# A change to a kernel

A Trainium2 kernel in raw Bass. Each change is traced through the code before it is run; then its result is given, and at the end why.

## The inputs

From the reference program:

~~~python
kernel_name = 'mk_xattn_ffn_d1_seqx_r8_c1ec95'
~~~

The reference program's inputs, by name, type and shape:

~~~text
x: float32 [32, 64, 256]
ctx_1024: float32 [32, 64, 128]
fside_BxSx2_0: float32 [32, 64, 2]
L0_xattn_Wq: float32 [256, 256]
L0_xattn_Wkv: float32 [128, 512]
L0_xattn_Wout: float32 [256, 256]
L0_xattn_bout: float32 [256]
L0_ffn_gate_weight: float32 [64, 256]
L0_ffn_gate_up_proj: float32 [64, 192, 256]
L0_ffn_down_proj: float32 [64, 256, 96]
~~~

## The kernel

This version passes the check below. Parts that the changes do not touch are left out, as marked.

~~~python
import math
import numpy as np
import concourse.bass as bass
from concourse import mybir
from contextlib import ExitStack
F32 = mybir.dt.float32
BF16 = mybir.dt.bfloat16
I32 = mybir.dt.int32
U32 = mybir.dt.uint32
ALU = mybir.AluOpType
ACT = mybir.ActivationFunctionType
AX = mybir.AxisListType
P = 128
BATCH, SEQ, DIM, CTX = 32, 64, 256, 128
HEADS, HD = 32, 8
EXPERTS, INNER, TOPK = 64, 96, 4
TOKENS = BATCH * SEQ
TILES = TOKENS // P
GROUPS = 4
HG = HEADS // GROUPS
PAIRS = HEADS // 2
PPG = PAIRS // GROUPS
EPS = 1e-5
SCALE = 1.0 / math.sqrt(HD)
TWO_PI = 2.0 * math.pi
ROW = DIM + 4
COL_DEST, COL_W, COL_EXP = DIM, DIM + 1, DIM + 2
BLOCKS = TOKENS * TOPK // P + EXPERTS
BG = 2
NG = 8
ROUND = BG * NG
NB = 8
C_ID, C_HM, C_IOTA, C_DEST, C_TRI, C_END = 0, 128, 136, 200, 204, 332
class Chain:
    def __init__(self, eng, sem, base=0):
        self.eng, self.sem, self.base, self.n = eng, sem, base, 0
    def after(self, instruction):
        self.n += 1
        instruction.then_inc(self.sem, 1)
    def sync(self):
        self.eng.wait_ge(self.sem, self.base + self.n)
def reached(eng, sem, value):
    if not isinstance(value, int) or value > 0:
        eng.wait_ge(sem, value)
def build(nc, x_d, ctxT_d, pos_d, wq_d, wk_d, wv_d, wo_d, bout_d, gate_d, gu_d, w2_d, const_d, blank_d, out_d):
    rows_d = nc.dram_tensor("rows_d", [BLOCKS * P, ROW], F32, kind="Internal").ap()
    res_d = nc.dram_tensor("res_d", [TOKENS * TOPK, DIM], F32, kind="Internal").ap()
    res_tok = res_d.rearrange("(t k) d -> t k d", k=TOPK)
    ctx = ExitStack()
    with ctx:
        def sb(name, shape, dt=F32):
            return ctx.enter_context(nc.sbuf_tensor(name, shape, dt))
        def sem(name):
            return ctx.enter_context(nc.semaphore(name))
        gu_sb = sb("gu_sb", [P, EXPERTS, 2, 2 * INNER])
# ... lines 56 to 62 left out
        blank = sb("blank", [P, ROW])
        ident = const[:, C_ID:C_ID + P]
# ... lines 65 to 68 left out
        ones_e = sb("ones_e", [P, EXPERTS])
# ... lines 70 to 73 left out
        trig = sb("trig", [P, 2, TILES, 4])
        nsin = sb("nsin", [P, TILES, 4])
        x_all = sb("x_all", [P, TILES, DIM])
        shared = sb("shared", [P, 8320])
        used = [0, 0]
        def part(phase, *dims):
            n = int(np.prod(dims))
            view = shared[:, used[phase - 1]:used[phase - 1] + n]
            used[phase - 1] += n
            names = "abcdef"[:len(dims)]
            return view.rearrange(f"p ({' '.join(names)}) -> p {' '.join(names)}", **dict(zip(names, dims)))
# ... lines 85 to 87 left out
        ve1 = sb("ve1", [P, 1])
        rstd1 = sb("rstd1", [P, 1])
        shift1 = sb("shift1", [P, 1])
        xhat = sb("xhat", [P, DIM])
        xhT = sb("xhT", [P, 2, P])
        k_sb = sb("k_sb", [P, DIM])
        k_cos = sb("k_cos", [P, DIM])
        k_sin = sb("k_sin", [P, DIM])
        k_rot = sb("k_rot", [P, DIM])
        q_sb = sb("q_sb", [P, DIM])
        q_cos = sb("q_cos", [P, DIM])
        q_sin = sb("q_sin", [P, DIM])
        q_rot = sb("q_rot", [P, DIM])
        q_diag = part(1, 2, GROUPS, P)
        k_mask = part(1, 2, GROUPS, HG, SEQ)
        v_pair = part(1, 2, 2, PAIRS, 2, HD + 1)
# ... lines 104 to 130 left out
        count = sb("count", [P, EXPERTS])
        room = sb("room", [P, EXPERTS])
        base = sb("base", [P, EXPERTS])
        base_room = sb("base_room", [P, EXPERTS])
        last = sb("last", [P, 1])
        rank = sb("rank", [P, EXPERTS])
        opens = sb("opens", [P, EXPERTS])
        newest = sb("newest", [P, EXPERTS])
        step_b = sb("step_b", [P, EXPERTS])
        spill = sb("spill", [P, EXPERTS])
        spill_b = sb("spill_b", [P, EXPERTS])
# ... lines 142 to 145 left out
        slot_k = sb("slot_k", [P, TOPK])
        slot_i = sb("slot_i", [P, 2, TOPK], I32)
        dest = sb("dest", [P, TOPK])
        xb = part(2, NG, BG, ROW)
        yb = part(2, NB, DIM)
        w2_sb = part(2, NB, DIM)[0:INNER]
        xbT = sb("xbT", [P, 2, 2, P])
        silu = sb("silu", [P, 2, INNER])
        hid = sb("hid", [P, 2, INNER])
        hidT = sb("hidT", [INNER, 2, P])
        NRES = 4
# ... lines 157 to 160 left out
        bank = [ctx.enter_context(nc.psum_tensor(f"bank{i}", [P, 512], F32)) for i in range(8)]
# ... lines 162 to 164 left out
        RANK = 256 + EXPERTS
        pp_xT, pp_gu, pp_hT, pp_y = bank[0:2], bank[2:4], bank[4:6], bank[6:8]
# ... lines 167 to 172 left out
        gu_in = sem("gu_in")
# ... lines 174 to 192 left out
        scattered = [sem(f"scattered{p}") for p in range(2)]
        dve_step = sem("dve_step")
        passed = sem("passed")
        xb_in = [sem(f"xb_in{n}") for n in range(NG)]
        w2_in = [sem(f"w2_in{n}") for n in range(NB)]
        xbT_done = sem("xbT_done"); xbT_ready = sem("xbT_ready"); gu_done = sem("gu_done")
        silu_ready = sem("silu_ready"); hid_ready = sem("hid_ready"); hT_done = sem("hT_done")
        hidT_ready = sem("hidT_ready"); y_done = sem("y_done"); yb_ready = sem("yb_ready")
        y_scattered = [sem(f"y_scattered{n}") for n in range(NB)]
# ... lines 202 to 204 left out
        def factors(i):
            cos = trig[:, 1, bass.ds(i, 1), :].unsqueeze(3).to_broadcast([P, HEADS, 4, 2])
            return (cos, nsin[:, bass.ds(i, 1), :].to_broadcast([P, HEADS, 4]),
                    trig[:, 0, bass.ds(i, 1), :].to_broadcast([P, HEADS, 4]))
        def alone(eng):
            eng.sem_inc(passed, 1)
        INIT = BLOCKS // 8
        GU_STEP = EXPERTS // 8
        def pipeline(eng, step, total=None, full=0):
            def stages(i):
                on = {"L"} if i + 1 < TILES else set()
                return on | {name for lag, name in enumerate("ABVMRE") if 0 <= i - lag < TILES}
            def run(i, p, half, on, base):
                if total is None:
                    return step(i, p, half, on)
                return step(i, p, half, on, base)
            everything = set("LABVMRE")
            for i in range(5):
                n = run(i, i % 2, i // 2, stages(i), total)
                total = total + n if total is not None else None
            start = total
            with eng.Fori(2, TILES // 2 - 1) as twos:
                base = None if start is None else twos * (2 * full) + (start - 4 * full)
                n = run(twos * 2 + 1, 1, twos, everything, base)
                m = run(twos * 2 + 2, 0, twos + 1, everything, None if start is None else base + full)
                assert start is None or (n == full and m == full), (n, m)
            total = None if start is None else start + full * (TILES - 6)
            for i in range(TILES - 1, TILES + 5):
                n = run(i, i % 2, i // 2, stages(i), total)
                total = total + n if total is not None else None
        block = ctx.enter_context(nc.Block())
        @block.sync
        def _(sp):
# ... lines 238 to 248 left out
            sp.dma_start(gate_sb[:], gate_d).then_inc(later_in, 16)
            sp.dma_start(blank[:], blank_d).then_inc(later_in, 16)
            sp.dma_start(x_all[:, 2:TILES], tiles[:, 2:TILES]).then_inc(rest_in, 16)
            sp.wait_ge(later_in, 16 * 4)
            view = rows_d.rearrange("(b p) c -> p b c", p=P)
            for k in range(8):
                reached(sp, kv_done, k // 2 + 1)
                sp.dma_start(view[:, k * INIT:(k + 1) * INIT, :],
                             blank[:].unsqueeze(1).to_broadcast([P, INIT, ROW])).then_inc(blank_rows, 16)
            for k in range(8):
                sp.wait_ge(kv_done, k + 5)
                r = slice(k * GU_STEP, (k + 1) * GU_STEP)
                sp.dma_start(gu_sb[:, r], gu_d[:, r]).then_inc(gu_in, 16)
            for p in range(2):
                sp.wait_ge(scattered[p], 16 * TOPK * TILES // 2)
            loads = rows_d.rearrange("(g j p) c -> g p j c", p=P, j=BG)
            def load_rows(rnd, n):
                if not isinstance(rnd, int) or rnd > 0:
                    for j in range(BG):
                        u = n * BG + j
                        sp.wait_ge(y_scattered[u % NB], ((rnd - 1) * (ROUND // NB) + u // NB + 1) * 16)
                sp.dma_start(xb[:, n], loads[bass.ds(rnd * NG + n, 1)].rearrange("g p j c -> (g p) j c")).then_inc(xb_in[n], 16)
            def load_down(rnd, n):
                sp.wait_ge(xb_in[n], (rnd + 1) * 16)
                alone(sp)
                for j in range(BG):
                    u = n * BG + j
                    e = sp.value_load(xb[0:1, n, j, COL_EXP:COL_EXP + 1].bitcast(I32), min_val=0, max_val=EXPERTS - 1)
                    reached(sp, y_done, rnd * ROUND + (u - NB + 1))
                    sp.dma_start(w2_sb[:, u % NB, :], w2_d[bass.ds(e, 1)].rearrange("e i d -> (e i) d")).then_inc(w2_in[u % NB], 16)
            AHEAD = 2
            for n in range(AHEAD):
                load_rows(0, n)
            for n in range(NG - AHEAD):
                load_rows(0, n + AHEAD)
                load_down(0, n)
            with sp.Fori(1, BLOCKS // ROUND) as rnd:
                for n in range(NG):
                    load_rows(rnd, n)
                    if n < AHEAD:
                        load_down(rnd - 1, n + NG - AHEAD)
                    else:
                        load_down(rnd, n - AHEAD)
            for n in range(NG - AHEAD, NG):
                load_down(BLOCKS // ROUND - 1, n)
            for n in range(NB):
                sp.wait_ge(y_scattered[n], BLOCKS // NB * 16)
            def load_results(i, j):
                reached(sp, fin_ready, i - NRES + 1)
                sp.dma_start(res[:, j], res_tok[bass.ds(i * P, P)]).then_inc(res_in[j], 16)
            for j in range(NRES):
                load_results(j, j)
# ... lines 301 to 305 left out
        def _(pool):
            g = nc.gpsimd
            g.memset(neg_half[:], -0.5).then_inc(consts_ready, 1)
            g.memset(ones_e[:], 1.0).then_inc(consts_ready, 1)
            g.memset(ones_bf[:], 1.0).then_inc(consts_ready, 1)
            g.memset(q_diag[:], 0.0).then_inc(consts_ready, 1)
            g.memset(v_pair[:], 0.0).then_inc(consts_ready, 1)
            pool.wait_ge(consts_ready, 5)
            for h in range(2):
                r = slice(h * SEQ, (h + 1) * SEQ)
                g.memset(v_pair[r, :, :, :, h, HD:HD + 1].rearrange("p s b n o -> p (s b n) o"), 1.0).then_inc(consts_ready, 1)
            def rstd(var, out, ready, n, done):
                pool.wait_ge(ready, n)
                g.tensor_tensor(out[:], var[:], neg_half[:], ALU.pow).then_inc(done, 1)
            def rotate(i, src, cos_part, sin_part, out, parts_ready, ready):
                alone(pool)
                cos, sin_e, sin_o = factors(i)
                s, c, o = (x[:].rearrange("p (h c two) -> p h c two", c=4, two=2) for x in (src, cos_part, sin_part))
                g.tensor_tensor(c, s, cos, ALU.mult)
                g.tensor_tensor(o[:, :, :, 0], s[:, :, :, 1], sin_e, ALU.mult)
                g.tensor_tensor(o[:, :, :, 1], s[:, :, :, 0], sin_o, ALU.mult).then_inc(parts_ready, 1)
                pool.wait_ge(parts_ready, i + 1)
                g.tensor_tensor(out[:], cos_part[:], sin_part[:], ALU.add).then_inc(ready, 1)
            def dispatch(q, ks):
                for k in ks:
                    g.indirect_dma_start(rows_d, bass.IndirectOffsetOnAxis(ap=slot_i[:, q, k:k + 1], axis=0),
                                         rows[:, q, k, :], None).then_inc(scattered[q], 16)
            def step(i, p, half, on):
# ... lines 334 to 355 left out
                if "A" in on:
                    if isinstance(i, int) and i == 0:
                        pool.wait_ge(later_in, 16 * 4)
                    pool.wait_ge(xhat_ready, i + 1)
                    tile = x_all[:, bass.ds(i, 1), :].rearrange("p o d -> p (o d)")
                    g.tensor_tensor(tile, tile, bout_sb[:], ALU.add).then_inc(bias_added, 1)
                if "R" in on:
                    pool.wait_ge(rank_read, i - 3)
                    g.tensor_tensor(slot_e[:], rank[:], base[:], ALU.add).then_inc(slot_e_ready, 1)
                    pool.wait_ge(step_ready, i - 3)
                    g.tensor_tensor(open_b[:], step_b[:], opens[:], ALU.mult).then_inc(open_ready, 1)
                    pool.wait_ge(open_ready, i - 3)
                    pool.wait_ge(slot_e_ready, i - 3)
                    g.tensor_tensor(base[:], base[:], open_b[:], ALU.add).then_inc(base_moved, 1)
                    pool.wait_ge(base_moved, i - 3)
                    g.tensor_tensor(base_room[:], base[:], room[:], ALU.add).then_inc(base_ready, 1)
                if isinstance(i, int) and i == 4:
                    pool.wait_ge(blank_rows, 16 * 8)
            pool.wait_ge(consts_ready, 7)
            rstd(ve1, rstd1, var1_ready, 1, rstd1_ready)
            pool.wait_ge(dve_const, 7)
            pipeline(pool, step)
            with pool.Fori(0, BLOCKS // ROUND) as rnd:
                for u in range(ROUND):
                    pool.wait_ge(yb_ready, rnd * ROUND + (u + 1))
                    alone(pool)
                    g.indirect_dma_start(
                        res_d, bass.IndirectOffsetOnAxis(ap=xb[:, u // BG, u % BG, COL_DEST:COL_DEST + 1].bitcast(I32), axis=0),
                        yb[:, u % NB, :], None, bounds_check=TOKENS * TOPK - 1, oob_is_err=False).then_inc(y_scattered[u % NB], 16)
        @block.scalar
        def _(act):
            a = nc.scalar
            def kmask_part(i, p, hs):
                for h in hs:
                    m = a.activation(k_mask[:, p, :, h, :], ps_kv[:, 0:256].rearrange("p (g k) -> p g k", g=GROUPS),
                                     ACT.Copy, scale=hmask[:, h:h + 1])
                return m
            def exp_group(i, g):
                n = i * GROUPS + g
                act.wait_ge(t_done, n + 1)
                reached(act, av_done, n - 1)
                a.activation(probT[:, g % 2].rearrange("p j q -> p (j q)"), ps_t[g % 2][:], ACT.Exp,
                             scale=SCALE).then_inc(prob_ready, 1)
            def turned_x(i):
                act.wait_ge(xT_done, i + 1)
                reached(act, q_done, i)
                a.copy(xhT[:].rearrange("p c t -> p (c t)"), ps_q[:, 0:256]).then_inc(xhT_ready, 1)
            def normed(out, x, rstd_, shift_):
                return a.activation(out, x, ACT.Identity, scale=rstd_[:, 0:1], bias=shift_[:, 0:1])
            def x_tile(i):
                return x_all[:, bass.ds(i, 1), :].rearrange("p o d -> p (o d)")
            def step(i, p, half, on):
                q = 1 - p
                if "L" in on:
# ... lines 410 to 468 left out
                if "V" in on:
                    act.wait_ge(aT_done, i - 1)
                    reached(act, wo_done, i - 2)
                    a.copy(attnT[:].rearrange("p c t -> p (c t)"), ps_c[:, 0:256]).then_inc(attnT_ready, 1)
                if "A" in on:
                    kmask_part(i, p, range(4, 5))
# ... lines 475 to 485 left out
            act.wait_ge(shift1_ready, 1)
            normed(xhat[:], x_tile(0), rstd1, shift1).then_inc(xhat_ready, 1)
            act.wait_ge(angles_ready, 1)
            a.activation(trig[:], ang[:], ACT.Sin).then_inc(trig_ready, 1)
            act.wait_ge(const_in, 16)
            act.wait_ge(consts_ready, 7)
            a.activation(expl[:, 0:1], neg_half[:], ACT.Exp).then_inc(passed, 1)
            turned_x(0)
            pipeline(act, step)
            def silu_block(b, u, rnd):
                p = u % 2
                act.wait_ge(gu_done, b + 1)
                reached(act, hid_ready, b - 1)
                a.activation(silu[:, p, :], pp_gu[p][:, 0:INNER], ACT.Silu).then_inc(silu_ready, 1)
            def hidT_block(b, u, rnd):
                p = u % 2
                act.wait_ge(hT_done, b + 1)
                reached(act, y_done, b - 1)
                a.copy(hidT[:, p, :], pp_hT[p][0:INNER, 0:P]).then_inc(hidT_ready, 1)
            def weigh_block(b, u, rnd):
                act.wait_ge(y_done, b + 1)
                reached(act, y_scattered[u % NB], (rnd * (ROUND // NB) + u // NB) * 16)
                a.activation(yb[:, u % NB, :], pp_y[u % 2][:, 0:DIM], ACT.Copy,
                             scale=xb[:, u // BG, u % BG, COL_W:COL_W + 1]).then_inc(yb_ready, 1)
            beats2(act, {1: silu_block, 2: hidT_block,
                         3: weigh_block})
            def store(i, j):
                act.wait_ge(fin_ready, i + 1)
                act.dma_start(out_d[bass.ds(i * P, P), :], fin[:, j, :]).then_inc(fin_out[j], 16)
            for j in range(NRES):
                store(j, j)
# ... lines 517 to 523 left out
        def _(dve):
# ... lines 525 to 530 left out
            first.sync()
            v.tensor_scalar(ve1[:], mv1[:, 1:2], EPS, None, ALU.add).then_inc(var1_ready, 1)
            prep = Chain(dve, dve_const)
            def link(instruction):
                prep.after(instruction)
                prep.sync()
# ... lines 537 to 541 left out
            dve.wait_ge(rstd1_ready, 1)
            v.scalar_tensor_tensor(shift1[:], mv1[:, 0:1], -1.0, rstd1[:], ALU.mult, ALU.mult).then_inc(shift1_ready, 1)
            link(v.tensor_scalar(ang[:, 1], ang[:, 0], math.pi / 2, None, ALU.add))
            NEAREST = 1.5 * 2.0 ** 23
            HI = 6.28125
# ... lines 547 to 549 left out
            link(v.scalar_tensor_tensor(ang[:], turns[:], -(TWO_PI - HI), ang[:], ALU.mult, ALU.add))
            v.tensor_scalar(ang[:], ang[:], 3.1415925, -3.1415925, ALU.min, ALU.max).then_inc(angles_ready, 1)
            dve.wait_ge(const_in, 16)
            v.tensor_copy(tri[:], const[:, C_TRI:C_TRI + P])
            v.tensor_copy(dest[:], const[:, C_DEST:C_DEST + TOPK])
            v.memset(count[:], 0.0)
            v.memset(room[:], 0.0)
            v.memset(base[:], 0.0)
            v.memset(base_room[:], 0.0)
            v.memset(last[:], -1.0)
            v.memset(rows[:, :, :, COL_EXP + 1:ROW], 0.0)
            dve.wait_ge(trig_ready, 1)
            link(v.tensor_scalar(nsin[:], trig[:, 0], -1.0, None, ALU.mult))
            dve.wait_ge(consts_ready, 7)
            def scores_of(g):
                return ps_s[g % 2][:].rearrange("p (h k) -> p h k", h=HG)
            def group_max(i, g):
                dve.wait_ge(s_done, i * GROUPS + g + 1)
                v.tensor_reduce(mx[:, g % 2, :], scores_of(g), AX.X, ALU.max).then_inc(max_ready, 1)
            def group_shift(i, g):
                n = i * GROUPS + g
                dve.wait_ge(max_ready, n + 1)
                reached(dve, t_done, n - 1)
                v.tensor_tensor(shifted[:, g % 2, :].rearrange("p (h k) -> p h k", h=HG), scores_of(g),
                                mx[:, g % 2, :].unsqueeze(2).to_broadcast([P, HG, SEQ]),
                                ALU.subtract).then_inc(shifted_ready, 1)
            def x_tile(i):
                return x_all[:, bass.ds(i, 1), :].rearrange("p o d -> p (o d)")
            def step(i, p, half, on, base_n):
                ch = Chain(dve, dve_step, base_n)
                def link(x):
                    ch.after(x)
                    ch.sync()
                B, V, M, R, L = (x in on for x in "BVMRL")
# ... lines 584 to 657 left out
                if V:
                    dve.wait_ge(rsum_ready, i - 1)
                    reached(dve, aT_done, i - 2)
                    v.tensor_tensor(attn[:].rearrange("p (h d) -> p h d", d=HD), o_view[:, :, 0:HD],
                                    rsum[:].unsqueeze(2).to_broadcast([P, HEADS, HD]), ALU.mult).then_inc(attn_ready, 1)
                if B:
                    group_max(i - 1, 2)
                if R:
                    dve.wait_ge(rank_done, i - 3)
                    v.tensor_tensor(rank[:], ps_c[:, RANK:RANK + EXPERTS], count[:], ALU.add)
                    v.tensor_tensor(count[:], ps_c[:, RANK + EXPERTS:RANK + 2 * EXPERTS], count[:], ALU.add).then_inc(rank_read, 1)
                if M:
                    dve.wait_ge(router_done, i - 2)
                    v.tensor_reduce(nmx[:], ps_c[:, 256:256 + EXPERTS], AX.X, ALU.max, negate=True).then_inc(nmx_ready, 1)
                if B:
                    group_shift(i - 1, 2)
                if R:
                    dve.wait_ge(rank_read, i - 3)
                    reached(dve, base_ready, i - 4)
                    ch.after(v.tensor_tensor(opens[:], count[:], room[:], ALU.is_gt))
                    ch.after(v.tensor_tensor(spill[:], rank[:], room[:], ALU.is_ge))
                if B:
                    group_max(i - 1, 3)
                if R:
                    ch.sync()
                    ch.after(v.tensor_tensor_scan(newest[:], ones_e[:], opens[:], last[:, 0:1], ALU.mult, ALU.add))
                    dve.wait_ge(rowvals_ready, i - 3)
                    v.tensor_scalar(rows[:, p, :, COL_W], top8[:, 0:TOPK], rwsum[:, 0:1], None, ALU.mult)
                if B:
                    group_shift(i - 1, 3)
                if R:
                    ch.sync()
                    ch.after(v.scalar_tensor_tensor(step_b[:], newest[:], float(P), base_room[:], ALU.mult, ALU.subtract))
                    v.scalar_tensor_tensor(room[:], opens[:], float(P), room[:], ALU.mult, ALU.add).then_inc(step_ready, 1)
                    v.tensor_copy(last[:], newest[:, EXPERTS - 1:EXPERTS])
                    ch.sync()
                    ch.after(v.tensor_tensor(spill_b[:], spill[:], step_b[:], ALU.mult))
                    ch.after(v.tensor_copy(rows[:, p, :, COL_DEST].bitcast(I32), dest[:]))
                    v.tensor_copy(rows[:, p, :, COL_EXP].bitcast(I32), idx8[:, 0:TOPK])
                    ch.sync()
# ... lines 698 to 703 left out
                    if not isinstance(i, int) or i >= 6:
                        dve.wait_ge(scattered[p], 16 * TOPK * (half + -2))
                    v.tensor_copy(slot_i[:, p, :], slot_k[:]).then_inc(slot_ready, 1)
                return ch.n
            pipeline(dve, step, first.n, CHAIN_FULL)
            def xbT_block(b, u, rnd):
                p = u % 2
                dve.wait_ge(xbT_done, b + 1)
                reached(dve, gu_done, b - 1)
                v.tensor_copy(xbT[:, p].rearrange("p c t -> p (c t)"), pp_xT[p][:, 0:DIM]).then_inc(xbT_ready, 1)
            def hid_block(b, u, rnd):
                p = u % 2
                dve.wait_ge(silu_ready, b + 1)
                reached(dve, hT_done, b - 1)
                v.tensor_tensor(hid[:, p, :], pp_gu[p][:, INNER:2 * INNER], silu[:, p, :], ALU.mult).then_inc(hid_ready, 1)
            beats2(dve, {0: xbT_block, 1: hid_block})
            def finish(i, j, k):
                dve.wait_ge(res_in[j], (k + 1) * 16)
                if not isinstance(i, int):
                    dve.wait_ge(fin_out[j], k * 16)
                v.tensor_reduce(fin[:, j, :], res[:, j].rearrange("p k d -> p d k"), AX.X, ALU.add).then_inc(sum_ready, 1)
                dve.wait_ge(sum_ready, i + 1)
                v.tensor_tensor(fin[:, j, :], fin[:, j, :], x_tile(i), ALU.add).then_inc(fin_ready, 1)
            for j in range(NRES):
                finish(j, j, 0)
# ... lines 729 to 733 left out
        def _(pe):
            t = nc.tensor
            def mm(out, lhsT, rhs, start=True, stop=True):
                return t.matmul(out, lhsT, rhs, start=start, stop=stop)
            def two_transposes(ps, src):
                for c in range(2):
                    m = t.transpose(ps[:, c * P:(c + 1) * P], src[:, c * P:(c + 1) * P], ident)
                return m
            def project(ps, lhsT, w):
                for c in range(2):
                    m = mm(ps, lhsT[:, c, :], w[:, c, :], start=c == 0, stop=c == 1)
                return m
            def scores(i, p, g):
                n = i * GROUPS + g
                if g == 0:
                    pe.wait_ge(qdiag_ready, i + 1)
                    pe.wait_ge(kmask_ready, i + 1)
                reached(pe, shifted_ready, n - 1)
                mm(ps_s[g % 2][:], q_diag[:, p, g, :], k_mask[:, p, g].rearrange("p h k -> p (h k)")).then_inc(s_done, 1)
            def turn(i, g):
                n = i * GROUPS + g
                pe.wait_ge(shifted_ready, n + 1)
                reached(pe, prob_ready, n - 1)
                for j in range(PPG):
                    m = t.transpose(ps_t[g % 2][:, j * P:(j + 1) * P], shifted[:, g % 2, j * P:(j + 1) * P], ident)
                m.then_inc(t_done, 1)
# ... lines 760 to 773 left out
            def turn_x(i):
                pe.wait_ge(xhat_ready, i + 1)
                reached(pe, qdiag_ready, i)
                two_transposes(ps_q[:, 0:256], xhat).then_inc(xT_done, 1)
            def step(i, p, half, on):
# ... lines 779 to 825 left out
                if "V" in on:
                    pe.wait_ge(attn_ready, i - 1)
                    reached(pe, expl_ready, i - 2)
                    two_transposes(ps_c[:, 0:256], attn).then_inc(aT_done, 1)
                if "A" in on:
                    pe.wait_ge(q_ready, i + 1)
                    alone(pe)
                    two_transposes(ps_q, q_rot).then_inc(qT_done, 1)
                if "B" in on:
                    turn(i - 1, 2)
# ... lines 836 to 847 left out
            turn_x(0)
            pe.wait_ge(weights_in, 16 * 3)
            pipeline(pe, step)
            pe.wait_ge(gu_in, 16 * 8)
            pe.wait_ge(slot_ready, TILES)
            def turn_block(b, u, rnd):
                p = u % 2
                if u % BG == 0:
                    pe.wait_ge(xb_in[u // BG], (rnd + 1) * 16)
                reached(pe, xbT_ready, b - 1)
                two_transposes(pp_xT[p], xb[:, u // BG, u % BG]).then_inc(xbT_done, 1)
            def gate_up_block(b, u, rnd):
                p = u % 2
                e = pe.value_load(xb[0:1, u // BG, u % BG, COL_EXP:COL_EXP + 1].bitcast(I32), min_val=0, max_val=EXPERTS - 1)
                pe.wait_ge(xbT_ready, b + 1)
                reached(pe, hid_ready, b - 1)
                for c in range(2):
                    m = mm(pp_gu[p][:, 0:2 * INNER], xbT[:, p, c, :],
                           gu_sb[:, bass.ds(e, 1), c, :].rearrange("p e n -> p (e n)"), start=c == 0, stop=c == 1)
                m.then_inc(gu_done, 1)
            def turn_hidden(b, u, rnd):
                p = u % 2
                pe.wait_ge(hid_ready, b + 1)
                reached(pe, hidT_ready, b - 1)
                t.transpose(pp_hT[p][0:INNER, 0:P], hid[:, p, :], ident).then_inc(hT_done, 1)
            def down_block(b, u, rnd):
                j, p = u % NB, u % 2
                pe.wait_ge(hidT_ready, b + 1)
                pe.wait_ge(w2_in[j], (rnd * (ROUND // NB) + u // NB + 1) * 16)
                reached(pe, yb_ready, b - 1)
                mm(pp_y[p][:, 0:DIM], hidT[:, p, :], w2_sb[:, j, :]).then_inc(y_done, 1)
            beats2(pe, {0: turn_block, 1: gate_up_block, 2: turn_hidden, 3: down_block})
def beats2(eng, stages):
    U = ROUND
    def beat(rounds, u):
        for s in sorted(stages):
            if isinstance(rounds, int) and not 0 <= rounds * U + u - s < BLOCKS:
                continue
            stages[s](rounds * U + (u - s), (u - s) % U, rounds + (u - s) // U)
    for u in range(U):
        beat(0, u)
    with eng.Fori(1, BLOCKS // U) as rounds:
        for u in range(U):
            beat(rounds, u)
    for u in range(max(stages)):
        beat(BLOCKS // U, u)
CHAIN_FULL = 23
def kernel(x, ctx_1024, fside_BxSx2_0, L0_xattn_Wq, L0_xattn_Wkv, L0_xattn_Wout, L0_xattn_bout,
           L0_ffn_gate_weight, L0_ffn_gate_up_proj, L0_ffn_down_proj):
    import concourse.bacc as bacc
    from concourse.bass_utils import run_bass_kernel_spmd
    def lay(a):
        return np.ascontiguousarray(a)
    def chunks(w):
        return lay(np.asarray(w).reshape(2, P, -1).transpose(1, 0, 2))
    wkv = np.asarray(L0_xattn_Wkv)
    const = np.zeros((P, C_END), np.float32)
    const[:, C_ID:C_ID + P] = np.eye(P)
    const[:, C_HM:C_HM + HG] = (np.arange(P)[:, None] % SEQ) // HD == np.arange(HG)
    const[:, C_IOTA:C_IOTA + EXPERTS] = np.arange(EXPERTS)
    const[:, C_DEST:C_DEST + TOPK] = np.arange(P)[:, None] * TOPK + np.arange(TOPK)
    const[:, C_TRI:C_TRI + P] = np.arange(P)[:, None] < np.arange(P)
    blank = np.zeros((P, ROW), np.int32)
    blank[:, COL_DEST] = 1 << 20
    arrays = {
        "x": lay(np.asarray(x).reshape(TOKENS, DIM)),
        "ctxT": lay(np.asarray(ctx_1024).reshape(TOKENS, CTX).T),
        "pos": lay(np.asarray(fside_BxSx2_0).reshape(TOKENS, 2)),
        "wq": chunks(L0_xattn_Wq),
        "wk": lay(wkv[:, :DIM]),
        "wv": lay(wkv[:, DIM:].reshape(CTX, PAIRS, 2, HD).transpose(0, 2, 1, 3).reshape(CTX, 2, DIM // 2)),
        "wo": chunks(L0_xattn_Wout),
        "bout": lay(np.broadcast_to(np.asarray(L0_xattn_bout), (P, DIM))),
        "gate": chunks(np.asarray(L0_ffn_gate_weight).T),
        "gu": lay(np.asarray(L0_ffn_gate_up_proj).transpose(2, 0, 1).reshape(2, P, EXPERTS, 2 * INNER).transpose(1, 2, 0, 3)),
        "w2": lay(np.asarray(L0_ffn_down_proj).transpose(0, 2, 1)),
        "const": const,
        "blank": blank.view(np.float32),
    }
    nc = bacc.Bacc("TRN2", target_bir_lowering=False, num_devices=1)
    aps = [nc.dram_tensor(f"in_{n}", a.shape, mybir.dt.from_np(a.dtype), kind="ExternalInput").ap() for n, a in arrays.items()]
    out = nc.dram_tensor("out", [TOKENS, DIM], F32, kind="ExternalOutput").ap()
    build(nc, *aps, out)
    r = run_bass_kernel_spmd(nc, [{f"in_{n}": a for n, a in arrays.items()}], core_ids=[0])
    return r.results[0]["out"].reshape(BATCH, SEQ, DIM)
~~~

## The check

Each version is built for the chip and then run in the instruction-level simulator with its race detector on. The run must end, and the outputs must be finite and agree with the reference within bounds. A version can fail by a data race, a semaphore race, a deadlock, NaN or inf, wrong values, a read of memory that it has not written, or a refusal by the build. The simulator fills memory that was never written with NaN and refuses most reads of bytes that still belong to an earlier tile. The race detector takes semaphore waits and drains, with what follows from them, as order. Queue order serves between TensorE's matmuls and transposes, except in the row-tile case below; on another engine it does not order a compute instruction's write after an earlier compute instruction's read, whatever the distance. It also counts as data races, when nothing orders them, two engines on one PSUM bank and 32-partition quadrant, reads included; two matmuls from different row tiles of one tiling mode into one bank and quadrant; and two Pool instructions in which different Q7 cores both read or both write the same 16 partitions, the cores being counted from each operand's start partition. A wait on an engine's compute instruction covers its earlier compute instructions. Most reads of SBUF or PSUM bytes last written under another tensor's name are refused, padding included.

## Change 1, to the kernel above

~~~diff
--- before.py
+++ after.py
@@ -25,11 +25,13 @@
 TWO_PI = 2.0 * math.pi
 ROW = DIM + 4
 COL_DEST, COL_W, COL_EXP = DIM, DIM + 1, DIM + 2
-BLOCKS = TOKENS * TOPK // P + EXPERTS
-BG = 2
+HALF = P // 2
+SUBS = TOKENS * TOPK // HALF + EXPERTS
+BLOCKS = SUBS // 2
+DUOS = BLOCKS // 2
 NG = 8
-ROUND = BG * NG
 NB = 8
+NW = 4
 C_ID, C_HM, C_IOTA, C_DEST, C_TRI, C_END = 0, 128, 136, 200, 204, 332
 class Chain:
     def __init__(self, eng, sem, base=0):
@@ -74,7 +76,7 @@
         trig = sb("trig", [P, 2, TILES, 4])
         nsin = sb("nsin", [P, TILES, 4])
         x_all = sb("x_all", [P, TILES, DIM])
-        shared = sb("shared", [P, 8320])
+        shared = sb("shared", [P, 13440])
         used = [0, 0]
         def part(phase, *dims):
             n = int(np.prod(dims))
@@ -88,16 +90,16 @@
         ve1 = sb("ve1", [P, 1])
         rstd1 = sb("rstd1", [P, 1])
         shift1 = sb("shift1", [P, 1])
-        xhat = sb("xhat", [P, DIM])
-        xhT = sb("xhT", [P, 2, P])
-        k_sb = sb("k_sb", [P, DIM])
-        k_cos = sb("k_cos", [P, DIM])
-        k_sin = sb("k_sin", [P, DIM])
-        k_rot = sb("k_rot", [P, DIM])
-        q_sb = sb("q_sb", [P, DIM])
-        q_cos = sb("q_cos", [P, DIM])
-        q_sin = sb("q_sin", [P, DIM])
-        q_rot = sb("q_rot", [P, DIM])
+        xhat = part(1, DIM)
+        xhT = part(1, 2, P)
+        k_sb = part(1, DIM)
+        k_cos = part(1, DIM)
+        k_sin = part(1, DIM)
+        k_rot = part(1, DIM)
+        q_sb = part(1, DIM)
+        q_cos = part(1, DIM)
+        q_sin = part(1, DIM)
+        q_rot = part(1, DIM)
         q_diag = part(1, 2, GROUPS, P)
         k_mask = part(1, 2, GROUPS, HG, SEQ)
         v_pair = part(1, 2, 2, PAIRS, 2, HD + 1)
@@ -132,10 +134,11 @@
         room = sb("room", [P, EXPERTS])
         base = sb("base", [P, EXPERTS])
         base_room = sb("base_room", [P, EXPERTS])
-        last = sb("last", [P, 1])
         rank = sb("rank", [P, EXPERTS])
         opens = sb("opens", [P, EXPERTS])
-        newest = sb("newest", [P, EXPERTS])
+        more = sb("more", [P, EXPERTS])
+        new_n = sb("new_n", [P, EXPERTS])
+        first_new = sb("first_new", [P, EXPERTS + 1])
         step_b = sb("step_b", [P, EXPERTS])
         spill = sb("spill", [P, EXPERTS])
         spill_b = sb("spill_b", [P, EXPERTS])
@@ -146,9 +149,11 @@
         slot_k = sb("slot_k", [P, TOPK])
         slot_i = sb("slot_i", [P, 2, TOPK], I32)
         dest = sb("dest", [P, TOPK])
-        xb = part(2, NG, BG, ROW)
+        xb = part(2, NG, 2, ROW)
         yb = part(2, NB, DIM)
-        w2_sb = part(2, NB, DIM)[0:INNER]
+        w2_sb = part(2, NB, 2, DIM)[0:INNER]
+        gu_now = part(2, NW, 2, 4 * INNER)
+        ids = sb("ids", [1, SUBS], I32)
         xbT = sb("xbT", [P, 2, 2, P])
         silu = sb("silu", [P, 2, INNER])
         hid = sb("hid", [P, 2, INNER])
@@ -193,6 +198,8 @@
         scattered = [sem(f"scattered{p}") for p in range(2)]
         dve_step = sem("dve_step")
         passed = sem("passed")
+        ids_in = sem("ids_in")
+        gu0_ready = sem("gu0_ready"); gu1_ready = sem("gu1_ready")
         xb_in = [sem(f"xb_in{n}") for n in range(NG)]
         w2_in = [sem(f"w2_in{n}") for n in range(NB)]
         xbT_done = sem("xbT_done"); xbT_ready = sem("xbT_ready"); gu_done = sem("gu_done")
@@ -208,6 +215,11 @@
                     trig[:, 0, bass.ds(i, 1), :].to_broadcast([P, HEADS, 4]))
         def alone(eng):
             eng.sem_inc(passed, 1)
+        def duo_experts(engine, duo):
+            _, experts = nc.values_load_multi_w_load_instructions(
+                ids[0:1, bass.ds(duo * 4, 4)], (engine,), min_val=0, max_val=EXPERTS - 1,
+                skip_runtime_bounds_check_because="a column's number of the 64 that max_index searched, or a blank row's zero")
+            return experts
         INIT = BLOCKS // 8
         GU_STEP = EXPERTS // 8
         def pipeline(eng, step, total=None, full=0):
@@ -261,36 +273,40 @@
                 sp.dma_start(gu_sb[:, r], gu_d[:, r]).then_inc(gu_in, 16)
             for p in range(2):
                 sp.wait_ge(scattered[p], 16 * TOPK * TILES // 2)
-            loads = rows_d.rearrange("(g j p) c -> g p j c", p=P, j=BG)
-            def load_rows(rnd, n):
+            with nc.allow_non_contiguous_dma(reason="one column's number of each half block"):
+                sp.dma_start(ids[:], rows_d.rearrange("(n r) c -> r n c", r=HALF)[0:1, :, COL_EXP].bitcast(I32)).then_inc(ids_in, 16)
+            loads = rows_d.rearrange("(g j p) c -> g p j c", p=P, j=2)
+            def load_rows(rnd, u):
                 if not isinstance(rnd, int) or rnd > 0:
-                    for j in range(BG):
-                        u = n * BG + j
-                        sp.wait_ge(y_scattered[u % NB], ((rnd - 1) * (ROUND // NB) + u // NB + 1) * 16)
-                sp.dma_start(xb[:, n], loads[bass.ds(rnd * NG + n, 1)].rearrange("g p j c -> (g p) j c")).then_inc(xb_in[n], 16)
-            def load_down(rnd, n):
-                sp.wait_ge(xb_in[n], (rnd + 1) * 16)
-                alone(sp)
-                for j in range(BG):
-                    u = n * BG + j
-                    e = sp.value_load(xb[0:1, n, j, COL_EXP:COL_EXP + 1].bitcast(I32), min_val=0, max_val=EXPERTS - 1)
-                    reached(sp, y_done, rnd * ROUND + (u - NB + 1))
-                    sp.dma_start(w2_sb[:, u % NB, :], w2_d[bass.ds(e, 1)].rearrange("e i d -> (e i) d")).then_inc(w2_in[u % NB], 16)
+                    for j in range(2):
+                        n = (2 * u + j) % NB
+                        sp.wait_ge(y_scattered[n], ((rnd - 1) * (2 * NG // NB) + 2 * u // NB + 1) * 16)
+                sp.dma_start(xb[:, u], loads[bass.ds(rnd * NG + u, 1)].rearrange("g p j c -> (g p) j c")).then_inc(xb_in[u], 16)
+            def load_down(rnd, u):
+                duo = rnd * NG + u
+                experts = duo_experts(mybir.EngineType.SP, duo)
+                for j in range(2):
+                    n, b = (2 * u + j) % NB, duo * 2 + j
+                    reached(sp, y_done, (b - NB + 1) * 2)
+                    for h in range(2):
+                        sp.dma_start(w2_sb[:, n, h, :],
+                                     w2_d[bass.ds(experts[2 * j + h], 1)].rearrange("e i d -> (e i) d")).then_inc(w2_in[n], 16)
             AHEAD = 2
-            for n in range(AHEAD):
-                load_rows(0, n)
-            for n in range(NG - AHEAD):
-                load_rows(0, n + AHEAD)
-                load_down(0, n)
-            with sp.Fori(1, BLOCKS // ROUND) as rnd:
-                for n in range(NG):
-                    load_rows(rnd, n)
-                    if n < AHEAD:
-                        load_down(rnd - 1, n + NG - AHEAD)
+            for u in range(AHEAD):
+                load_rows(0, u)
+            sp.wait_ge(ids_in, 16)
+            for u in range(NG - AHEAD):
+                load_rows(0, u + AHEAD)
+                load_down(0, u)
+            with sp.Fori(1, DUOS // NG) as rnd:
+                for u in range(NG):
+                    load_rows(rnd, u)
+                    if u < AHEAD:
+                        load_down(rnd - 1, u + NG - AHEAD)
                     else:
-                        load_down(rnd, n - AHEAD)
-            for n in range(NG - AHEAD, NG):
-                load_down(BLOCKS // ROUND - 1, n)
+                        load_down(rnd, u - AHEAD)
+            for u in range(NG - AHEAD, NG):
+                load_down(DUOS // NG - 1, u)
             for n in range(NB):
                 sp.wait_ge(y_scattered[n], BLOCKS // NB * 16)
             def load_results(i, j):
@@ -375,12 +391,12 @@
             rstd(ve1, rstd1, var1_ready, 1, rstd1_ready)
             pool.wait_ge(dve_const, 7)
             pipeline(pool, step)
-            with pool.Fori(0, BLOCKS // ROUND) as rnd:
-                for u in range(ROUND):
-                    pool.wait_ge(yb_ready, rnd * ROUND + (u + 1))
+            with pool.Fori(0, DUOS // NG) as rnd:
+                for u in range(2 * NG):
+                    pool.wait_ge(yb_ready, rnd * (2 * NG) + (u + 1))
                     alone(pool)
                     g.indirect_dma_start(
-                        res_d, bass.IndirectOffsetOnAxis(ap=xb[:, u // BG, u % BG, COL_DEST:COL_DEST + 1].bitcast(I32), axis=0),
+                        res_d, bass.IndirectOffsetOnAxis(ap=xb[:, u // 2, u % 2, COL_DEST:COL_DEST + 1].bitcast(I32), axis=0),
                         yb[:, u % NB, :], None, bounds_check=TOKENS * TOPK - 1, oob_is_err=False).then_inc(y_scattered[u % NB], 16)
         @block.scalar
         def _(act):
@@ -492,23 +508,44 @@
             a.activation(expl[:, 0:1], neg_half[:], ACT.Exp).then_inc(passed, 1)
             turned_x(0)
             pipeline(act, step)
-            def silu_block(b, u, rnd):
-                p = u % 2
-                act.wait_ge(gu_done, b + 1)
+            def turned_hidden(duo, j):
+                b = duo * 2 + j
+                act.wait_ge(hT_done, b + 1)
+                reached(act, y_done, (b - 1) * 2)
+                a.copy(hidT[:, j, :], pp_hT[j][0:INNER, 0:P]).then_inc(hidT_ready, 1)
+            def fetch_weights(duo, u, j, experts):
+                b = duo * 2 + j
+                reached(act, gu_done, (b - NW + 1) * 2)
+                a.copy(gu_now[:, (2 * u + j) % NW, 1, :],
+                       gu_sb[:, bass.ds(experts[2 * j + 1], 1)].rearrange("p e c n -> p (e c n)")).then_inc(gu1_ready, 1)
+            def gated(duo, j):
+                b = duo * 2 + j
+                act.wait_ge(gu_done, (b + 1) * 2)
                 reached(act, hid_ready, b - 1)
-                a.activation(silu[:, p, :], pp_gu[p][:, 0:INNER], ACT.Silu).then_inc(silu_ready, 1)
-            def hidT_block(b, u, rnd):
-                p = u % 2
-                act.wait_ge(hT_done, b + 1)
-                reached(act, y_done, b - 1)
-                a.copy(hidT[:, p, :], pp_hT[p][0:INNER, 0:P]).then_inc(hidT_ready, 1)
-            def weigh_block(b, u, rnd):
-                act.wait_ge(y_done, b + 1)
-                reached(act, y_scattered[u % NB], (rnd * (ROUND // NB) + u // NB) * 16)
-                a.activation(yb[:, u % NB, :], pp_y[u % 2][:, 0:DIM], ACT.Copy,
-                             scale=xb[:, u // BG, u % BG, COL_W:COL_W + 1]).then_inc(yb_ready, 1)
-            beats2(act, {1: silu_block, 2: hidT_block,
-                         3: weigh_block})
+                a.activation(silu[:, j, :], pp_gu[j][:, 0:INNER], ACT.Silu).then_inc(silu_ready, 1)
+            def result(duo, u, rnd, j):
+                b, n = duo * 2 + j, (2 * u + j) % NB
+                act.wait_ge(y_done, (b + 1) * 2)
+                reached(act, y_scattered[n], (rnd * (2 * NG // NB) + 2 * u // NB) * 16)
+                a.copy(yb[:, n, :], pp_y[j][:, 0:DIM]).then_inc(yb_ready, 1)
+            def duo_beat(at):
+                new, mid, old = at(0), at(1), at(2)
+                if old:
+                    for j in range(2):
+                        turned_hidden(old[0], j)
+                if new:
+                    experts = duo_experts(mybir.EngineType.Activation, new[0])
+                for j in range(2):
+                    if new:
+                        fetch_weights(new[0], new[1], j, experts)
+                    if mid:
+                        gated(mid[0], j)
+                if old:
+                    for j in range(2):
+                        result(*old, j)
+            act.wait_ge(ids_in, 16)
+            act.wait_ge(gu_in, 16 * 8)
+            duos(act, duo_beat)
             def store(i, j):
                 act.wait_ge(fin_ready, i + 1)
                 act.dma_start(out_d[bass.ds(i * P, P), :], fin[:, j, :]).then_inc(fin_out[j], 16)
@@ -556,7 +593,7 @@
             v.memset(room[:], 0.0)
             v.memset(base[:], 0.0)
             v.memset(base_room[:], 0.0)
-            v.memset(last[:], -1.0)
+            v.memset(first_new[:, 0:1], 0.0)
             v.memset(rows[:, :, :, COL_EXP + 1:ROW], 0.0)
             dve.wait_ge(trig_ready, 1)
             link(v.tensor_scalar(nsin[:], trig[:, 0], -1.0, None, ALU.mult))
@@ -675,22 +712,24 @@
                     dve.wait_ge(rank_read, i - 3)
                     reached(dve, base_ready, i - 4)
                     ch.after(v.tensor_tensor(opens[:], count[:], room[:], ALU.is_gt))
+                    ch.after(v.scalar_tensor_tensor(more[:], room[:], float(HALF), count[:], ALU.add, ALU.is_lt))
                     ch.after(v.tensor_tensor(spill[:], rank[:], room[:], ALU.is_ge))
                 if B:
                     group_max(i - 1, 3)
                 if R:
                     ch.sync()
-                    ch.after(v.tensor_tensor_scan(newest[:], ones_e[:], opens[:], last[:, 0:1], ALU.mult, ALU.add))
+                    link(v.tensor_tensor(new_n[:], opens[:], more[:], ALU.add))
+                    ch.after(v.tensor_tensor_scan(first_new[:, 1:EXPERTS + 1], ones_e[:], new_n[:], first_new[:, 0:1], ALU.mult, ALU.add))
                     dve.wait_ge(rowvals_ready, i - 3)
                     v.tensor_scalar(rows[:, p, :, COL_W], top8[:, 0:TOPK], rwsum[:, 0:1], None, ALU.mult)
                 if B:
                     group_shift(i - 1, 3)
                 if R:
                     ch.sync()
-                    ch.after(v.scalar_tensor_tensor(step_b[:], newest[:], float(P), base_room[:], ALU.mult, ALU.subtract))
-                    v.scalar_tensor_tensor(room[:], opens[:], float(P), room[:], ALU.mult, ALU.add).then_inc(step_ready, 1)
-                    v.tensor_copy(last[:], newest[:, EXPERTS - 1:EXPERTS])
-                    ch.sync()
+                    ch.after(v.scalar_tensor_tensor(step_b[:], first_new[:, 0:EXPERTS], float(HALF), base_room[:], ALU.mult, ALU.subtract))
+                    v.scalar_tensor_tensor(room[:], new_n[:], float(HALF), room[:], ALU.mult, ALU.add).then_inc(step_ready, 1)
+                    ch.sync()
+                    v.tensor_copy(first_new[:, 0:1], first_new[:, EXPERTS:EXPERTS + 1])
                     ch.after(v.tensor_tensor(spill_b[:], spill[:], step_b[:], ALU.mult))
                     ch.after(v.tensor_copy(rows[:, p, :, COL_DEST].bitcast(I32), dest[:]))
                     v.tensor_copy(rows[:, p, :, COL_EXP].bitcast(I32), idx8[:, 0:TOPK])
@@ -706,17 +745,36 @@
                     v.tensor_copy(slot_i[:, p, :], slot_k[:]).then_inc(slot_ready, 1)
                 return ch.n
             pipeline(dve, step, first.n, CHAIN_FULL)
-            def xbT_block(b, u, rnd):
-                p = u % 2
+            def turned_rows(duo, j):
+                b = duo * 2 + j
                 dve.wait_ge(xbT_done, b + 1)
-                reached(dve, gu_done, b - 1)
-                v.tensor_copy(xbT[:, p].rearrange("p c t -> p (c t)"), pp_xT[p][:, 0:DIM]).then_inc(xbT_ready, 1)
-            def hid_block(b, u, rnd):
-                p = u % 2
+                reached(dve, gu_done, (b - 1) * 2)
+                v.tensor_copy(xbT[:, j].rearrange("p c t -> p (c t)"), pp_xT[j][:, 0:DIM]).then_inc(xbT_ready, 1)
+            def fetch_weights(duo, u, j, experts):
+                b = duo * 2 + j
+                reached(dve, gu_done, (b - NW + 1) * 2)
+                v.tensor_copy(gu_now[:, (2 * u + j) % NW, 0, :],
+                              gu_sb[:, bass.ds(experts[2 * j], 1)].rearrange("p e c n -> p (e c n)")).then_inc(gu0_ready, 1)
+            def hidden(duo, u, j):
+                b = duo * 2 + j
                 dve.wait_ge(silu_ready, b + 1)
                 reached(dve, hT_done, b - 1)
-                v.tensor_tensor(hid[:, p, :], pp_gu[p][:, INNER:2 * INNER], silu[:, p, :], ALU.mult).then_inc(hid_ready, 1)
-            beats2(dve, {0: xbT_block, 1: hid_block})
+                v.scalar_tensor_tensor(hid[:, j, :], pp_gu[j][:, INNER:2 * INNER], xb[:, u, j, COL_W:COL_W + 1],
+                                       silu[:, j, :], ALU.mult, ALU.mult).then_inc(hid_ready, 1)
+            def duo_beat(at):
+                new, mid = at(0), at(1)
+                if new:
+                    experts = duo_experts(mybir.EngineType.DVE, new[0])
+                    for j in range(2):
+                        turned_rows(new[0], j)
+                for j in range(2):
+                    if new:
+                        fetch_weights(new[0], new[1], j, experts)
+                    if mid:
+                        hidden(mid[0], mid[1], j)
+            dve.wait_ge(ids_in, 16)
+            dve.wait_ge(gu_in, 16 * 8)
+            duos(dve, duo_beat)
             def finish(i, j, k):
                 dve.wait_ge(res_in[j], (k + 1) * 16)
                 if not isinstance(i, int):
@@ -848,50 +906,69 @@
             turn_x(0)
             pe.wait_ge(weights_in, 16 * 3)
             pipeline(pe, step)
-            pe.wait_ge(gu_in, 16 * 8)
             pe.wait_ge(slot_ready, TILES)
-            def turn_block(b, u, rnd):
-                p = u % 2
-                if u % BG == 0:
-                    pe.wait_ge(xb_in[u // BG], (rnd + 1) * 16)
+            def turn_rows(duo, u, rnd, j):
+                b = duo * 2 + j
+                if j == 0:
+                    pe.wait_ge(xb_in[u], (rnd + 1) * 16)
                 reached(pe, xbT_ready, b - 1)
-                two_transposes(pp_xT[p], xb[:, u // BG, u % BG]).then_inc(xbT_done, 1)
-            def gate_up_block(b, u, rnd):
-                p = u % 2
-                e = pe.value_load(xb[0:1, u // BG, u % BG, COL_EXP:COL_EXP + 1].bitcast(I32), min_val=0, max_val=EXPERTS - 1)
+                two_transposes(pp_xT[j], xb[:, u, j]).then_inc(xbT_done, 1)
+            def turn_hidden(duo, j):
+                b = duo * 2 + j
+                pe.wait_ge(hid_ready, b + 1)
+                reached(pe, hidT_ready, b - 1)
+                t.transpose(pp_hT[j][0:INNER, 0:P], hid[:, j, :], ident).then_inc(hT_done, 1)
+            def gate_up(duo, u, j):
+                b, n = duo * 2 + j, (2 * u + j) % NW
                 pe.wait_ge(xbT_ready, b + 1)
                 reached(pe, hid_ready, b - 1)
+                pe.wait_ge(gu0_ready, b + 1)
+                pe.wait_ge(gu1_ready, b + 1)
                 for c in range(2):
-                    m = mm(pp_gu[p][:, 0:2 * INNER], xbT[:, p, c, :],
-                           gu_sb[:, bass.ds(e, 1), c, :].rearrange("p e n -> p (e n)"), start=c == 0, stop=c == 1)
-                m.then_inc(gu_done, 1)
-            def turn_hidden(b, u, rnd):
-                p = u % 2
-                pe.wait_ge(hid_ready, b + 1)
-                reached(pe, hidT_ready, b - 1)
-                t.transpose(pp_hT[p][0:INNER, 0:P], hid[:, p, :], ident).then_inc(hT_done, 1)
-            def down_block(b, u, rnd):
-                j, p = u % NB, u % 2
+                    for h in range(2):
+                        r = slice(h * HALF, (h + 1) * HALF)
+                        m = mm(pp_gu[j][r, 0:2 * INNER], xbT[:, j, c, r],
+                               gu_now[:, n, h, c * 2 * INNER:(c + 1) * 2 * INNER], start=c == 0, stop=c == 1)
+                        if c == 1:
+                            m.then_inc(gu_done, 1)
+            def down(duo, u, rnd, j):
+                b, n = duo * 2 + j, (2 * u + j) % NB
                 pe.wait_ge(hidT_ready, b + 1)
-                pe.wait_ge(w2_in[j], (rnd * (ROUND // NB) + u // NB + 1) * 16)
+                pe.wait_ge(w2_in[n], (rnd * (2 * NG // NB) + 2 * u // NB + 1) * 32)
                 reached(pe, yb_ready, b - 1)
-                mm(pp_y[p][:, 0:DIM], hidT[:, p, :], w2_sb[:, j, :]).then_inc(y_done, 1)
-            beats2(pe, {0: turn_block, 1: gate_up_block, 2: turn_hidden, 3: down_block})
-def beats2(eng, stages):
-    U = ROUND
-    def beat(rounds, u):
-        for s in sorted(stages):
-            if isinstance(rounds, int) and not 0 <= rounds * U + u - s < BLOCKS:
-                continue
-            stages[s](rounds * U + (u - s), (u - s) % U, rounds + (u - s) // U)
-    for u in range(U):
-        beat(0, u)
-    with eng.Fori(1, BLOCKS // U) as rounds:
-        for u in range(U):
-            beat(rounds, u)
-    for u in range(max(stages)):
-        beat(BLOCKS // U, u)
-CHAIN_FULL = 23
+                for h in range(2):
+                    r = slice(h * HALF, (h + 1) * HALF)
+                    mm(pp_y[j][r, 0:DIM], hidT[:, j, r], w2_sb[:, n, h, :]).then_inc(y_done, 1)
+            def duo_beat(at):
+                new, mid, old = at(0), at(1), at(2)
+                for j in range(2):
+                    if new:
+                        turn_rows(*new, j)
+                for j in range(2):
+                    if old:
+                        turn_hidden(old[0], j)
+                for j in range(2):
+                    if mid:
+                        gate_up(mid[0], mid[1], j)
+                for j in range(2):
+                    if old:
+                        down(*old, j)
+            duos(pe, duo_beat)
+def duos(eng, beat):
+    def at(rounds, u):
+        def lagging(s):
+            if isinstance(rounds, int) and not 0 <= rounds * NG + u - s < DUOS:
+                return None
+            return rounds * NG + (u - s), (u - s) % NG, rounds + (u - s) // NG
+        return lagging
+    for u in range(NG):
+        beat(at(0, u))
+    with eng.Fori(1, DUOS // NG) as rounds:
+        for u in range(NG):
+            beat(at(rounds, u))
+    for u in range(2):
+        beat(at(DUOS // NG, u))
+CHAIN_FULL = 25
 def kernel(x, ctx_1024, fside_BxSx2_0, L0_xattn_Wq, L0_xattn_Wkv, L0_xattn_Wout, L0_xattn_bout,
            L0_ffn_gate_weight, L0_ffn_gate_up_proj, L0_ffn_down_proj):
     import concourse.bacc as bacc
~~~

### Trace

1. The hunks, in order.
 - Constants: HALF=64, SUBS=8192/64+64=192, BLOCKS=96, DUOS=48, NW=4; BG and ROUND go.
 - `shared` grows from 8320 to 13440 floats. Ten buffers (`xhat` to `q_rot`) move to phase 1.
 - `last` and `newest` are replaced by `more`, `new_n`, `first_new`.
 - Phase 2: `xb` the same size, `w2_sb` doubled, `gu_now` added; `ids` [1,192]. Semaphores `ids_in`, `gu0_ready`, `gu1_ready`.
 - `duo_experts` loads four numbers.
 - SP: `ids` load, `load_rows` and `load_down` by duo.
 - Pool: scatter bounds.
 - ACT: fetch, silu, copies, result without scale.
 - DVE: routing by half blocks, then fetch and hidden with the weight.
 - PE: half-partition matmuls, two increments per block on `gu_done` and `y_done`.
 - `duos` replaces `beats2`; CHAIN_FULL is 25.

2. Size of `shared`. Phase 2: 8·2·260=4160, 8·256=2048, 8·2·256=4096, 4·2·384=3072, sum 13376, under 13440. Phase 1: at most 8320 before, plus 2560, gives 10880. Both fit.

3. SBUF total. Growth is 20480 bytes minus 10240, plus about 1.3 KB for the new small tensors and `ids`. Lines 56-62, 104-130 and 157-160 are left out, so no total can be formed. The large visible items (`gu_sb` 98304, `shared` 53760, `x_all` 16384) make 168448. A squeeze is possible and stays an open risk.

4. Does phase 2 overwrite live phase-1 bytes, now that `xb` lies over `xhat`, `k_rot` and `q_diag`? SP loads only after `sp.wait_ge(scattered[p], 512)` for both p. The last scatter follows `slot_ready` of tile 15, which follows `rank_done` of tile 15 on PE. That covers PE's earlier reads of these buffers, and through them Pool's and ACT's work. DVE and ACT first write `gu_now` after `ids_in`, whose DMA SP issues after the same waits. All views belong to the one tensor `shared`, so the name rule is kept.

5. Routing arithmetic. `opens` is count>room, `more` is (room+64)<count. A tile adds at most 128 rows per expert and count≤room holds before it, so `new_n` is 0, 1 or 2. The scan writes `first_new[1:65]` from `first_new[0]`: an inclusive sum, so `first_new[e]` is e's first new half block. `step_b`=first_new·64−(base+room), so a spilled row lands at first_new·64+rank−room, through 127 across two contiguous halves. Pool's base becomes first_new·64−old room, and later rows continue in the same run. With count 70, room 0: two halves, rows 0..69, first row of each filled. Total halves are at most 192. The first row of each opened half is always filled, so `ids` holds the right expert; untouched halves hold blank 0.

6. DVE order here. `opens`, `more`, `spill` are followed by `ch.sync()`; `new_n` is linked; the scan is synced before `step_b` reads it. The copy into `first_new[:,0:1]` overwrites what `step_b` and the scan read: `ch.sync()` stands just before it, covering `step_b`. The copy's read of element 64 against the next scan's write: `spill_b` after it is counted and synced. The `room` write is likewise earlier than counted `spill_b`. Pool reads `room` and `step_b` after `step_ready`, and DVE rewrites them after `base_ready` i-4. The chain gains two entries, `more` and `new_n`: 23+2=25, which satisfies the assertion. `first_new[:,0:1]` is memset before a linked instruction.

7. `ids` load. Source [1,192], one element per 64 rows, destination [1,192], all elements written. Blank rows precede scatters by Pool's `blank_rows` wait, scatters precede this DMA. SP, ACT and DVE each wait `ids_in` 16 before `duo_experts`. The removed `alone(sp)` stood after an `xb_in` wait which SP no longer needs, since it reads only `ids`.

8. w2 slots. Block b uses slot b%8. SP waits `y_done`≥(b-7)·2: block b-8's two matmuls done. PE waits (rnd·2+2u//8+1)·32: u=0 gives 32, u=4 gives 64, round 5 u=7 gives 384=12·32. A later use's DMAs start only after PE has met the earlier wait, so no partial count can mix.

9. gu_now slots. Slot (2u+j)%4 is b%4; DVE and ACT wait (b-3)·2: block b-4 finished. They write disjoint h. PE waits both `gu0_ready` and `gu1_ready` b+1. The `gu_in` wait moved from PE to DVE and ACT, the only remaining readers of `gu_sb`. Copy shapes are 384 against 1·2·192.

10. Matmuls. Outputs at partitions 0-63 and 64-127, K=128 for gate/up, 96 for down. Does the second h's start clear the first's bits? The Trainium skill's PSUM page bounds the cleared region to bank × written quadrants: quadrants 0-1 against 2-3. All use the same row tile, so queue order serves. Both halves' last matmul increments, in order; waits use (b+1)·2. Start partition 64 is a legal column position.

11. PSUM sharing. Silu (ACT) reads `pp_gu[j]`, DVE reads after `silu_ready` b+1, PE rewrites after `hid_ready` b-1. `pp_xT` is held by `xbT_ready` b-1, `pp_hT` by `hidT_ready` b-1, `pp_y` by `yb_ready` b-1. Operands: `hidden` has one PSUM tensor input, two SBUF operands starting at partition 0: legal.

12. SBUF reuse. `xbT[j]` waits `gu_done` (b-1)·2, `silu[j]` waits `hid_ready` b-1, `hid[j]` waits `hT_done` b-1, `hidT[j]` waits `y_done` (b-1)·2. `yb` waits `y_scattered` (rnd·2+2u//8)·16. `xb[:,u]` reload waits both blocks' scatters of the previous round; DVE's new read of COL_W precedes `hid_ready`, hence y, hence the scatter. Final wait is 12·16.

13. Deadlock, beat k. DVE `turned_rows(k)` waits `gu_done` of duo k-1, issued in PE beat k after `turn_rows(k)` and `turn_hidden(k-2)`. Those need `xbT_ready` k-1 and `hid_ready` k-2, both DVE beat k-1. `gate_up(k-1)` needs fetches of beat k-1. ACT `turned_hidden(k-2)` needs PE's transpose in beat k, before `down(k-2)`, which needs it. ACT's fetch needs duo k-2, done in PE beat k-1. No cycle. SP `load_down(d)` waits duo d-4; rows are loaded to d+2. `load_rows(d)` waits scatter d-8, whose w2 is issued. First trips skip non-positive values. The tail beats 48 and 49 drop `new`, then `mid`, leaving duo 47 finished.

14. Weighing. No race, cycle, wrong index or value fault follows from the printed lines. The riskiest new access is `gu_now` under four-slot reuse, closed by `reached(..., gu_done, (b - NW + 1) * 2)`; the `first_new` copy is closed by its preceding `ch.sync()`. What remains is SBUF space with unseen allocations, and builder acceptance of the multi-value load. The forecast is a pass, with a build refusal for space as the main alternative.

Verdict before the run: it passes the check (chance of passing: 77 in 100).

### Result

The version passed the check. It also gave the right result on a Trainium2 chip.

## Why change 1 passed

A near version failed with a data race:

~~~text
RaceCondition: Single-core race (core 0)
WRITE(first_new) without proper synchronization with prior op READ(first_new) which is DVE instruction #112, but this WRITE is only synchronized with DVE instructions through #109.
Prior Instruction I-3310 : DVE TensorScalarPtr wait:S[dve_step]>=30 out=[dt.float32@step_b_set:[[64, 128], [1, 64]]] in=[dt.float32@first_new_set:[[65, 128], [1, 64]], 64, dt.float32@base_room_set:[[64, 128], [1, 64]]] op0=AluOpType.mult reverse0=False op1=AluOpType.subtract reverse1=False apply_transpose=False is_tensor_scalar_addr=False is_scalar_tensor_tensor=True is_tensor_tensor_scan=False negate_second_output=False  update:S[dve_step]++1
[cut]
~~~

From that version to this one:

~~~diff
--- before.py
+++ after.py
@@ -729,6 +729,6 @@
                     ch.after(v.scalar_tensor_tensor(step_b[:], first_new[:, 0:EXPERTS], float(HALF), base_room[:], ALU.mult, ALU.subtract))
                     v.scalar_tensor_tensor(room[:], new_n[:], float(HALF), room[:], ALU.mult, ALU.add).then_inc(step_ready, 1)
+                    ch.sync()
                     v.tensor_copy(first_new[:, 0:1], first_new[:, EXPERTS:EXPERTS + 1])
-                    ch.sync()
                     ch.after(v.tensor_tensor(spill_b[:], spill[:], step_b[:], ALU.mult))
                     ch.after(v.tensor_copy(rows[:, p, :, COL_DEST].bitcast(I32), dest[:]))
~~~

The place most easily broken is `first_new[:, 0:1]`. In one tile it is the scan's carry-in and element 0 of the `first_new[:, 0:EXPERTS]` that `step_b` reads, and then it is overwritten with element `EXPERTS` for the next tile. That is a write after a read on DVE, where the check does not take queue order as order. The `ch.sync()` printed directly before the copy waits for the counted `step_b` instruction, and with it for the earlier scan.

The near version put that sync after the copy. Its message names the pair: the read is I-3310, DVE instruction #112, output `step_b_set`, while the write to `first_new` was synchronized only through #109. Nothing else differs in the lines. The moved sync still precedes `spill_b`, so `step_b` is also complete before it is read.

In the kernel before the change the copy could stand ahead of the sync. It wrote `last`, which the step instruction did not read (that one read `newest`), and the scan that read `last` was already covered by the sync before `step_b`. Merging the two tensors removed that protection.

The rule, that queue order does not put a DVE write after an earlier read, comes from the check's description and the message. This version ran correctly on a chip; the near version's chip behaviour is not run.

The trace in hindsight. The forecast was right. Step 6 decided it: it takes the copy's overwrite of what `step_b` and the scan read, and closes it with the `ch.sync()` just before, the very line the near version lacks there. Recounted and holding: 13376 floats in phase 2, 168448 bytes for the three large tensors, 192 half blocks, 25 chain entries, 384 for the last `w2_in` wait. Step 3 rested on left-out allocations, and step 14 kept space and the multi-value load open; the build's success settles both. The 23 entries of the old chain lie partly in left-out lines; the asserted total of 25 held in the build.

To carry over. When a change merges a carried value into the buffer that other instructions of the same step read, check that a semaphore wait or an explicit drain covering the last such reader stands before the carry is overwritten, even when all of them run on DVE.
